# Attention B on the Vector engine: scheduling of the first query tile's key and query RMS-norm steps around its six rotary chunks

A Trainium2 kernel in raw Bass, reviewed for correctness before it was run.

## The reference

~~~python
import numpy as np
import jax
import jax.numpy as jnp
def _softmax(x, axis=-1):
    return jax.nn.softmax(x, axis=axis)
def _gelu(x):
    return jax.nn.gelu(x, approximate=True)
def _silu(x):
    return jax.nn.silu(x)
def _sigmoid(x):
    return jax.nn.sigmoid(x)
def _layernorm(x, axis=-1, eps=1e-05):
    m = jnp.mean(x, axis=axis, keepdims=True)
    v = jnp.var(x, axis=axis, keepdims=True)
    return (x - m) / jnp.sqrt(v + eps)
def _scatter_add(tgt, idx, src, axis=0):
    return tgt.at[idx].add(src)
def _segment_sum(src, seg, n):
    return jax.ops.segment_sum(src, seg, n)
kernel_name = 'mk_hybrid_d1_jaxref_r8_a47c65'
def setup_inputs(seed: int=0):
    np.random.seed(seed)
    _w = jnp.asarray
    def _L0_attn_a_setup():
        import jax, jax.numpy as jnp
        import numpy as np
        B, S, H = (4, 256, 256)
        key = jax.random.key(seed)
        k1, k2, k3 = jax.random.split(key, 3)
        xav_qkv = float(np.sqrt(6.0 / (H + 3 * H)))
        xav_out = float(np.sqrt(6.0 / (H + H)))
        return {'hidden_states': jax.random.normal(k1, (B, S, H), dtype=jnp.float32), 'w_qkv': jax.random.uniform(k2, (3 * H, H), minval=-xav_qkv, maxval=xav_qkv, dtype=jnp.float32), 'b_qkv': jnp.zeros((3 * H,), dtype=jnp.float32), 'w_out': jax.random.uniform(k3, (H, H), minval=-xav_out, maxval=xav_out, dtype=jnp.float32), 'b_out': jnp.zeros((H,), dtype=jnp.float32)}
    _L0_attn_a_in = _L0_attn_a_setup()
    def _L0_attn_b_setup():
        import jax, jax.numpy as jnp
        import numpy as np
        ROPE_BASE = 10000.0
        ROPE_SCALE = 1.0
        ATTN_SCALE = 0.08838834764831845
        WINDOW = 128
        EPS = 1e-06
        def rms_norm(x, scale):
            var = jnp.mean(jnp.square(x), axis=-1, keepdims=True)
            return x * jax.lax.rsqrt(var + EPS) * scale
        def apply_rope(x, positions):
            H = x.shape[-1]
            frac = jnp.arange(0, H, 2, dtype=jnp.float32) / H
            timescale = ROPE_BASE ** frac
            sinusoid = positions[..., None].astype(jnp.float32) / timescale
            sinusoid = sinusoid / ROPE_SCALE
            sin = jnp.sin(sinusoid)[:, :, None, :]
            cos = jnp.cos(sinusoid)[:, :, None, :]
            x1, x2 = jnp.split(x, 2, axis=-1)
            return jnp.concatenate([x1 * cos - x2 * sin, x2 * cos + x1 * sin], axis=-1).astype(x.dtype)
        key = jax.random.key(seed)
        ks = jax.random.split(key, 4)
        B, T, D, N, K, H = (1, 512, 256, 16, 8, 128)
        return {'x': jax.random.normal(ks[0], (B, T, D), jnp.float32), 'q_kernel': jax.random.normal(ks[1], (N, D, H), jnp.float32) * D ** (-0.5), 'kv_kernel': jax.random.normal(ks[2], (2, K, D, H), jnp.float32) * D ** (-0.5), 'out_kernel': jax.random.normal(ks[3], (N, H, D), jnp.float32) * (N * H) ** (-0.5), 'q_norm_scale': jnp.ones((H,), jnp.float32), 'k_norm_scale': jnp.ones((H,), jnp.float32)}
    _L0_attn_b_in = _L0_attn_b_setup()
    def _L0_ffn_setup():
        import jax, jax.numpy as jnp
        import numpy as np
        TOP_K = 6
        CAP_FACTOR = 2
        def _moe_block(x2d, wg_router, w_gate, w_up, w_down, ws_gate, ws_up, ws_down):
            T, D = x2d.shape
            E = wg_router.shape[0]
            scores = jax.nn.softmax(x2d @ wg_router.T, axis=-1)
            topk_w, topk_idx = jax.lax.top_k(scores, TOP_K)
            topk_w = topk_w / (jnp.sum(topk_w, axis=-1, keepdims=True) + 1e-20)
            flat_idx = topk_idx.reshape(-1)
            oh = jax.nn.one_hot(flat_idx, E, dtype=jnp.int32)
            pos = jnp.cumsum(oh, axis=0) - 1
            pos_in_e = jnp.take_along_axis(pos, flat_idx[:, None], axis=1)[:, 0]
            C = CAP_FACTOR * (T * TOP_K // E)
            valid = pos_in_e < C
            safe_pos = jnp.where(valid, pos_in_e, 0)
            tok_id = jnp.repeat(jnp.arange(T), TOP_K)
            vmask = valid[:, None].astype(x2d.dtype)
            x_rep = x2d[tok_id] * vmask
            xe = jnp.zeros((E, C, D), x2d.dtype).at[flat_idx, safe_pos].add(x_rep)
            g = jnp.einsum('ecd,edf->ecf', xe, w_gate)
            u = jnp.einsum('ecd,edf->ecf', xe, w_up)
            ye = jnp.einsum('ecf,efd->ecd', jax.nn.silu(g) * u, w_down)
            y_tok = ye[flat_idx, safe_pos] * vmask
            y = jnp.sum(y_tok.reshape(T, TOP_K, D) * topk_w[..., None], axis=1)
            sh = jax.nn.silu(x2d @ ws_gate) * (x2d @ ws_up) @ ws_down
            return y + sh
        key = jax.random.key(seed)
        ks = jax.random.split(key, 9)
        B, S, D, F, E = (1, 256, 256, 176, 32)
        FS = F * 2
        s = 0.02
        return {'hidden_states': jax.random.normal(ks[0], (B, S, D), jnp.float32), 'wg_router': jax.random.normal(ks[1], (E, D), jnp.float32) * s, 'w_gate': jax.random.normal(ks[2], (E, D, F), jnp.float32) * s, 'w_up': jax.random.normal(ks[3], (E, D, F), jnp.float32) * s, 'w_down': jax.random.normal(ks[4], (E, F, D), jnp.float32) * s, 'ws_gate': jax.random.normal(ks[5], (D, FS), jnp.float32) * s, 'ws_up': jax.random.normal(ks[6], (D, FS), jnp.float32) * s, 'ws_down': jax.random.normal(ks[7], (FS, D), jnp.float32) * s}
    _L0_ffn_in = _L0_ffn_setup()
    _d = {'L0_attn_a_hidden_states': _L0_attn_a_in['hidden_states'], 'L0_attn_a_w_qkv': _L0_attn_a_in['w_qkv'], 'L0_attn_a_b_qkv': _L0_attn_a_in['b_qkv'], 'L0_attn_a_w_out': _L0_attn_a_in['w_out'], 'L0_attn_a_b_out': _L0_attn_a_in['b_out'], 'L0_attn_b_q_kernel': _L0_attn_b_in['q_kernel'], 'L0_attn_b_kv_kernel': _L0_attn_b_in['kv_kernel'], 'L0_attn_b_out_kernel': _L0_attn_b_in['out_kernel'], 'L0_attn_b_q_norm_scale': _L0_attn_b_in['q_norm_scale'], 'L0_attn_b_k_norm_scale': _L0_attn_b_in['k_norm_scale'], 'L0_ffn_wg_router': _L0_ffn_in['wg_router'], 'L0_ffn_w_gate': _L0_ffn_in['w_gate'], 'L0_ffn_w_up': _L0_ffn_in['w_up'], 'L0_ffn_w_down': _L0_ffn_in['w_down'], 'L0_ffn_ws_gate': _L0_ffn_in['ws_gate'], 'L0_ffn_ws_up': _L0_ffn_in['ws_up'], 'L0_ffn_ws_down': _L0_ffn_in['ws_down']}
    _x0 = _d['L0_attn_a_hidden_states']
    _d['L0_attn_a_hidden_states'] = jax.random.normal(jax.random.fold_in(jax.random.key(seed), 1), (2, 512, 256), dtype=_x0.dtype)
    del _x0
    return _d
def reference(L0_attn_a_hidden_states, L0_attn_a_w_qkv, L0_attn_a_b_qkv, L0_attn_a_w_out, L0_attn_a_b_out, L0_attn_b_q_kernel, L0_attn_b_kv_kernel, L0_attn_b_out_kernel, L0_attn_b_q_norm_scale, L0_attn_b_k_norm_scale, L0_ffn_wg_router, L0_ffn_w_gate, L0_ffn_w_up, L0_ffn_w_down, L0_ffn_ws_gate, L0_ffn_ws_up, L0_ffn_ws_down):
    def _L0_attn_a_ref(hidden_states, w_qkv, b_qkv, w_out, b_out):
        import jax, jax.numpy as jnp
        import numpy as np
        B, S, H = (4, 256, 256)
        Bc, Sc, Hc = hidden_states.shape
        scaling = jnp.sqrt(jnp.asarray(Hc, hidden_states.dtype))
        qkv = jnp.einsum('bsh,oh->bso', hidden_states, w_qkv) + b_qkv
        q, k, v = jnp.split(qkv, 3, axis=-1)
        scores = jnp.einsum('bqh,bkh->bqk', q, k) / scaling
        probs = jax.nn.softmax(scores, axis=-1)
        context = jnp.einsum('bqk,bkh->bqh', probs, v)
        out = jnp.einsum('bsh,oh->bso', context, w_out) + b_out
        return out
    def _L0_attn_b_ref(x, q_kernel, kv_kernel, out_kernel, q_norm_scale, k_norm_scale):
        import jax, jax.numpy as jnp
        import numpy as np
        ROPE_BASE = 10000.0
        ROPE_SCALE = 1.0
        ATTN_SCALE = 0.08838834764831845
        WINDOW = 128
        EPS = 1e-06
        def rms_norm(x, scale):
            var = jnp.mean(jnp.square(x), axis=-1, keepdims=True)
            return x * jax.lax.rsqrt(var + EPS) * scale
        def apply_rope(x, positions):
            H = x.shape[-1]
            frac = jnp.arange(0, H, 2, dtype=jnp.float32) / H
            timescale = ROPE_BASE ** frac
            sinusoid = positions[..., None].astype(jnp.float32) / timescale
            sinusoid = sinusoid / ROPE_SCALE
            sin = jnp.sin(sinusoid)[:, :, None, :]
            cos = jnp.cos(sinusoid)[:, :, None, :]
            x1, x2 = jnp.split(x, 2, axis=-1)
            return jnp.concatenate([x1 * cos - x2 * sin, x2 * cos + x1 * sin], axis=-1).astype(x.dtype)
        B, T, D = x.shape
        N, _, H = q_kernel.shape
        K = kv_kernel.shape[1]
        G = N // K
        q = jnp.einsum('btd,ndh->btnh', x, q_kernel)
        kv = jnp.einsum('bsd,ckdh->cbskh', x, kv_kernel)
        k, v = (kv[0], kv[1])
        q = rms_norm(q, q_norm_scale)
        k = rms_norm(k, k_norm_scale)
        positions = jnp.broadcast_to(jnp.arange(T)[None, :], (B, T))
        q = apply_rope(q, positions)
        k = apply_rope(k, positions)
        i = jnp.arange(T)[:, None]
        j = jnp.arange(T)[None, :]
        mask = (j <= i) & (i - j < WINDOW)
        qg = q.reshape(B, T, K, G, H)
        logits = jnp.einsum('btkgh,bskh->bkgts', qg * ATTN_SCALE, k)
        logits = jnp.where(mask[None, None, None], logits, jnp.finfo(logits.dtype).min)
        probs = jax.nn.softmax(logits, axis=-1)
        enc = jnp.einsum('bkgts,bskh->btkgh', probs, v).reshape(B, T, N, H)
        return jnp.einsum('btnh,nhd->btd', enc, out_kernel)
    def _L0_ffn_ref(hidden_states, wg_router, w_gate, w_up, w_down, ws_gate, ws_up, ws_down):
        import jax, jax.numpy as jnp
        import numpy as np
        TOP_K = 6
        CAP_FACTOR = 2
        def _moe_block(x2d, wg_router, w_gate, w_up, w_down, ws_gate, ws_up, ws_down):
            T, D = x2d.shape
            E = wg_router.shape[0]
            scores = jax.nn.softmax(x2d @ wg_router.T, axis=-1)
            topk_w, topk_idx = jax.lax.top_k(scores, TOP_K)
            topk_w = topk_w / (jnp.sum(topk_w, axis=-1, keepdims=True) + 1e-20)
            flat_idx = topk_idx.reshape(-1)
            oh = jax.nn.one_hot(flat_idx, E, dtype=jnp.int32)
            pos = jnp.cumsum(oh, axis=0) - 1
            pos_in_e = jnp.take_along_axis(pos, flat_idx[:, None], axis=1)[:, 0]
            C = CAP_FACTOR * (T * TOP_K // E)
            valid = pos_in_e < C
            safe_pos = jnp.where(valid, pos_in_e, 0)
            tok_id = jnp.repeat(jnp.arange(T), TOP_K)
            vmask = valid[:, None].astype(x2d.dtype)
            x_rep = x2d[tok_id] * vmask
            xe = jnp.zeros((E, C, D), x2d.dtype).at[flat_idx, safe_pos].add(x_rep)
            g = jnp.einsum('ecd,edf->ecf', xe, w_gate)
            u = jnp.einsum('ecd,edf->ecf', xe, w_up)
            ye = jnp.einsum('ecf,efd->ecd', jax.nn.silu(g) * u, w_down)
            y_tok = ye[flat_idx, safe_pos] * vmask
            y = jnp.sum(y_tok.reshape(T, TOP_K, D) * topk_w[..., None], axis=1)
            sh = jax.nn.silu(x2d @ ws_gate) * (x2d @ ws_up) @ ws_down
            return y + sh
        B, S, D = hidden_states.shape
        x2d = hidden_states.reshape(-1, D)
        out = _moe_block(x2d, wg_router, w_gate, w_up, w_down, ws_gate, ws_up, ws_down)
        return out.reshape(B, S, D)
    x = L0_attn_a_hidden_states
    x = x + _L0_attn_a_ref(_layernorm(x, axis=-1), L0_attn_a_w_qkv, L0_attn_a_b_qkv, L0_attn_a_w_out, L0_attn_a_b_out)
    x = x + _L0_ffn_ref(_layernorm(x, axis=-1), L0_ffn_wg_router, L0_ffn_w_gate, L0_ffn_w_up, L0_ffn_w_down, L0_ffn_ws_gate, L0_ffn_ws_up, L0_ffn_ws_down)
    x = x + _L0_attn_b_ref(_layernorm(x, axis=-1), L0_attn_b_q_kernel, L0_attn_b_kv_kernel, L0_attn_b_out_kernel, L0_attn_b_q_norm_scale, L0_attn_b_k_norm_scale)
    x = x + _L0_ffn_ref(_layernorm(x, axis=-1), L0_ffn_wg_router, L0_ffn_w_gate, L0_ffn_w_up, L0_ffn_w_down, L0_ffn_ws_gate, L0_ffn_ws_up, L0_ffn_ws_down)
    return x
_drawn_inputs = setup_inputs
def setup_inputs(seed=0):
    import zlib
    import numpy as np
    out = dict(_drawn_inputs(seed))
    spreads = {'L0_attn_a_b_qkv': (0.0, 0.1),
     'L0_attn_a_b_out': (0.0, 0.1),
     'L0_attn_b_q_norm_scale': (1.0, 0.57),
     'L0_attn_b_k_norm_scale': (1.0, 0.6)}
    factors = {'L0_ffn_wg_router': 5.714,
     'L0_ffn_w_gate': 5.085,
     'L0_ffn_w_up': 5.002,
     'L0_ffn_w_down': 5.002}
    for name, (base, spread) in spreads.items():
        noise = np.random.default_rng([zlib.crc32(name.encode()), seed]).standard_normal(out[name].shape)
        drawn = base * np.exp(spread * noise) if base else spread * noise
        out[name] = jnp.asarray(drawn.astype(out[name].dtype))
    for name, factor in factors.items():
        out[name] = (out[name] * factor).astype(out[name].dtype)
    return out
~~~

## The kernel before

This version passed the check below.

Parts that the change does not touch are left out, as marked.

~~~python
from contextlib import ExitStack
import concourse.bass as bass
import numpy as np
from concourse import mybir
ALU = mybir.AluOpType
ACT = mybir.ActivationFunctionType
F32 = mybir.dt.float32
F32R = mybir.dt.float32r
BF16 = mybir.dt.bfloat16
I32 = mybir.dt.int32
U16 = mybir.dt.uint16
U32 = mybir.dt.uint32
X = mybir.AxisListType.X
P = 128
D = 256
DC = D // P
TOK = 1024
TILES = TOK // P
BATCHES = 2
BT = TILES // BATCHES
SEQ = BT * P
E = 32
TOP_K = 6
F_EXP = 176
F_SH = 352
CAP = 2 * (TOK * TOP_K // E)
SLOTS = E * CAP
ST = 2
MAIN = ST * P
assert CAP == MAIN + P
MOST_FULL = min(E, (TOK * TOP_K) // (MAIN + 1))
CLEARED = 16 * (SLOTS // P // (2 * TOP_K) + -(-E // (2 * TOP_K)))
ROUNDS = (MOST_FULL + 7) // 8
F_HALF = F_EXP // 2
GU = 2 * F_EXP
EW = DC * GU + 2 * D
SHT = (F_SH + P - 1) // P
SW = 3 * D
LOGITS, PICKS, PLACES, FULL = range(1, 5)
NOWHERE = 1.0e6
NQ = 16
NKV = 8
HD = 128
WINDOW = 128
QKV_B = (NQ + 2 * NKV) * HD
WB = QKV_B - 4 * HD
CH = 4
K_CHUNKS = NKV // CH
Q_CHUNKS = NQ // CH
CHUNKS = 2 * K_CHUNKS + Q_CHUNKS
T_ORDER = [2, 3, 0, 1, 4, 5]
PLACE = [0, 1, 2, 3, 2, 3]
T_STEP = [3, 4, 4, 5, 6, 7]
SCALE_B = 0.08838834764831845
EPS_LN = 1e-5
EPS_RMS = 1e-6
MASKED = -1e30
OVER = 21504
STEPS_RSQRT = 12
STEPS_A = 2 * BT + STEPS_RSQRT + 2 * BT
STEPS_B = 2 * BT + STEPS_RSQRT + BT * (2 * STEPS_RSQRT + 1) + 3 * NKV * BT
RSQRT_MAGIC = float(0x5F3759DF)
# ... lines 63 to 70 left out
def program(nc, x_in, w_qkv_a, b_qkv_a, w_out_a, b_out_a, w_qkv_b, w_out_b, q_scale, k_scale, w_router,
            w_shared, w_gate_up, w_down, identity_in, before_in, rope_in, mask_in, slot_rows, expert_out, out):
    with ExitStack() as ctx:
        def sb(name, shape, dt=F32):
            return ctx.enter_context(nc.sbuf_tensor(name, shape, dt))
        def sem(name):
            return ctx.enter_context(nc.semaphore(name))
# ... lines 78 to 161 left out
        bank = [ctx.enter_context(nc.psum_tensor(f"bank{k}", [P, 512], F32)) for k in range(8)]
# ... lines 163 to 172 left out
        def phase(prefix, names):
            return {n: sem(f"{prefix}_{n}") for n in names.split()}
        a = phase("a", "step xn xnT xhi xlo whi wlo qk_mm qk v_mm v s_mm max exp p pt_mm pt ctx_mm ctx"
                       " o_mm x bias")
        f = [phase(f"f{k}", "step xn xnT xhi xlo route_mm routed exp whi wlo g_mm u_mm"
                            " silu hid hhi hlo d_mm raw0 raw1 dn0 dn1 y0 y1 yt_mm x sent dhi ewlo edlo in0 in1 t_mm thi"
                            " tlo gu_mm gate h ht_mm hthi htlo dn_mm copied out0 out1 got0 got1 x2")
             for k in range(2)]
        bb = phase("b", "step xn xnT xhi xlo whi wlo tab proj sq rotated sum rk rot krot t_mm t v"
                        " s_mm max exp p pt_mm pt e_mm e o_mm x")
        block = ctx.enter_context(nc.Block())
# ... lines 184 to 945 left out
        def attention_a_dve(dve):
# ... lines 947 to 949 left out
            with dve.Fori(0, BATCHES) as b:
                steps = Steps(dve, a["step"], b * STEPS_A)
                normalise(steps, BT * b, a["xn"])
                for c in range(DC):
# ... lines 954 to 992 left out
        def ffn_dve(dve, s, x_ready, x_count, tiles, between=None):
            steps = Steps(dve, s["step"])
            dve.wait_ge(x_ready, x_count)
            normalise(steps, 0, s["xn"], TILES)
# ... lines 997 to 1100 left out
            for u in range(2 * SHT):
                j, h = u // 2, u % 2
                dve.wait_ge(s["u_mm"], u + 1)
                dve.wait_ge(s["silu"], u + 1)
                if u >= 2:
                    dve.wait_ge(s["hhi"], u - 1)
                nc.vector.tensor_tensor(hid[:, h, :], gated[:, h, :], bank[5][:, :], ALU.mult) \
                    .then_inc(s["hid"], 1)
                dve.wait_ge(s["hhi"], u + 1)
                if u >= 2:
                    dve.wait_ge(s["d_mm"], u - 1)
                nc.vector.tensor_tensor(h_lo[:, h, :], hid[:, h, :], h_hi[:, h, :].bitcast(F32),
                                        ALU.subtract).then_inc(s["hlo"], 1)
                if h == 0 and 1 <= j < SHT - 1:
                    shared_weights(j + 1)
            for h in range(2):
                dve.wait_ge(s["d_mm"], 2 * (SHT - 1) + h + 1)
                nc.vector.tensor_copy(yT[:, 1, h * SEQ:(h + 1) * SEQ], bank[2 * h + 1][:, :]) \
                    .then_inc(s["y1"], 1)
            for k in range(TILES // 2):
                dve.wait_ge(s["yt_mm"], k + 1)
                xt = x_tok[:, 2 * k:2 * k + 2, :]
                nc.vector.tensor_tensor(xt, xt, split(bank[4 + k][:, :], 2), ALU.add).then_inc(s["x"], 1)
            def split_rows(k, par, early=False):
                e = 2 * k + par
                if not early:
                    dve.wait_ge(s["gu_mm"], ST * e - ST)
                for c in range(DC):
                    x = slice(c * MAIN, (c + 1) * MAIN)
                    dve.wait_ge(s["thi"], DC * e + c + 1)
                    nc.vector.tensor_tensor(xe_lo[:, par, x], bank[c][:, 0:MAIN], xe_hi[:, par, x].bitcast(F32),
                                            ALU.subtract).then_inc(s["tlo"], 1)
            def hidden(u, v, early=False):
                dve.wait_ge(s["gate"], u + 1)
                if not (early and v < 2):
                    dve.wait_ge(s["ht_mm"], u - 1)
                nc.vector.tensor_tensor(h_sb[:, v % 2, :], gate_sb[:, v % 2, :], bank[2 + v % 2][:, F_EXP:GU],
                                        ALU.mult).then_inc(s["h"], 1)
            def split_hidden(u, v, early=False):
                dve.wait_ge(s["hthi"], u + 1)
                if not (early and v < 2):
                    dve.wait_ge(s["dn_mm"], u - 1)
                nc.vector.tensor_tensor(he_lo[0:F_HALF, v % 2, :], bank[4 + v % 2][0:F_HALF, 0:2 * P],
                                        he_hi[0:F_HALF, v % 2, :].bitcast(F32), ALU.subtract) \
                    .then_inc(s["htlo"], 1)
            def split_down(k, par, early=False):
                e = 2 * k + par
                dve.wait_ge(s["dhi"], e + 1)
                if not early:
                    dve.wait_ge(s["dn_mm"], ST * e - ST)
                w = slice(DC * GU, EW)
                nc.vector.tensor_tensor(we_lo[0:F_HALF, par, w], raw[0:F_HALF, 1 - par, w],
                                        we_hi[0:F_HALF, par, w].bitcast(F32), ALU.subtract) \
                    .then_inc(s["edlo"], 1)
            def pair(k, early=False, end=False):
                for v in range(2 * ST):
                    par, m = v // ST, v % ST
                    u = 2 * ST * k + v
                    hidden(u, v, early)
                    if m == 0 and not (end and par):
                        split_rows(k + par, 1 - par, early and par == 0)
                    if not (early and v < 1):
                        split_hidden(u - 1, (v - 1) % (2 * ST), early)
                    if m == 1 and not (end and par):
                        split_down(k + par, 1 - par, early and par == 0)
            split_rows(0, 0, early=True)
            split_down(0, 0, early=True)
            pair(0, early=True)
            with dve.Fori(1, E // 2 - 1) as k:
                pair(k)
            pair(E // 2 - 1, end=True)
            split_hidden(ST * E - 1, 2 * ST - 1)
            count = dve.value_load(full_count[0:1, 0:1], min_val=1, max_val=MOST_FULL)
            with dve.Fori(0, count) as j:
                for c in range(DC):
                    x = slice(c * MAIN, c * MAIN + P)
                    dve.wait_ge(s["thi"], DC * j + (DC * E + c + 1))
                    nc.vector.tensor_tensor(xe_lo[:, 0, x], bank[c][:, 0:P], xe_hi[:, 0, x].bitcast(F32),
                                            ALU.subtract).then_inc(s["tlo"], 1)
                w = slice(DC * GU, EW)
                dve.wait_ge(s["dhi"], j + (E + 1))
                nc.vector.tensor_tensor(we_lo[0:F_HALF, 0, w], raw[0:F_HALF, 1, w],
                                        we_hi[0:F_HALF, 0, w].bitcast(F32), ALU.subtract).then_inc(s["edlo"], 1)
                dve.wait_ge(s["gate"], j + (ST * E + 1))
                nc.vector.tensor_tensor(h_sb[:, 0, :], gate_sb[:, 0, :], bank[2][:, F_EXP:GU], ALU.mult) \
                    .then_inc(s["h"], 1)
                dve.wait_ge(s["hthi"], j + (ST * E + 1))
                nc.vector.tensor_tensor(he_lo[0:F_HALF, 0, :], bank[4][0:F_HALF, 0:2 * P],
                                        he_hi[0:F_HALF, 0, :].bitcast(F32), ALU.subtract) \
                    .then_inc(s["htlo"], 1)
            steps.wait()
            for i in range(tiles):
                add_experts(dve, s, steps, i, picks[:, i % 2])
                if between and i < DC:
                    between(i)
        def split_weights_b(c):
            w_raw = split(w_raw_b, DC)
            nc.vector.wait_ge(bb["whi"], 2 * c + 2)
            part_hi = halves[:, 0, c * WB:(c + 1) * WB]
            nc.vector.tensor_tensor(halves[:, 1, c * WB:(c + 1) * WB], w_raw[:, c, 0:WB],
                                    part_hi.bitcast(F32), ALU.subtract).then_inc(bb["wlo"], 1)
            nc.vector.tensor_tensor(wb(1, c, CHUNKS - 1), w_raw[:, c, WB:QKV_B],
                                    wb(0, c, CHUNKS - 1).bitcast(F32), ALU.subtract).then_inc(bb["wlo"], 1)
        def attention_b_dve(dve):
            dve.wait_ge(bb["tab"], 4)
            KQ = K_CHUNKS + Q_CHUNKS
            with dve.Fori(0, BATCHES) as b:
                steps = Steps(dve, bb["step"], b * STEPS_B)
                dve.wait_ge(f[0]["x2"], BT * b + BT)
                normalise(steps, BT * b, bb["xn"])
                for c in range(DC):
                    dve.wait_ge(bb["xhi"], DC * b + c + 1)
                    nc.vector.tensor_tensor(xT_lo[:, c, 0:SEQ], bank[c][:, :], xT_hi[:, c, 0:SEQ].bitcast(F32),
                                            ALU.subtract).then_inc(bb["xlo"], 1)
                def residual(i):
                    dve.wait_ge(bb["o_mm"], NKV * (BT * b + i + 1))
                    xt = x_tok[:, bass.ds(BT * b + i, 1), :].rearrange("p o d -> p (o d)")
                    nc.vector.tensor_tensor(xt, xt, bank[4][:, 0:D], ALU.add).then_inc(bb["x"], 1)
                def rotate(i, c, newton):
                    n = KQ * i + c
                    tab = 2 if c < K_CHUNKS else 0
                    heads = split(bank[c % 2][:, :], CH)
                    dve.wait_ge(bb["sq"], KQ * BT * b + n + 1)
                    if n >= 2:
                        dve.wait_ge(bb["rot"], KQ * BT * b + n - 1)
                    cos = tables[:, tab, i, :].unsqueeze(1).to_broadcast([P, CH, HD])
                    nc.vector.tensor_tensor(rope_a[:, c % 2], heads, cos, ALU.mult)
                    newton()
                    for half in range(2):
                        to = slice(half * HD // 2, (half + 1) * HD // 2)
                        of = slice((1 - half) * HD // 2, (2 - half) * HD // 2)
                        sin = tables[:, tab + 1, i, to].unsqueeze(1).to_broadcast([P, CH, HD // 2])
                        last = nc.vector.tensor_tensor(rope_b[:, c % 2, :, to], heads[:, :, of], sin, ALU.mult)
                        if half == 0:
                            newton()
                    last.then_inc(bb["rotated"], 1)
                def sums(i, c):
                    dve.wait_ge(bb["sq"], KQ * (BT * b + i) + c + 1)
                    nc.vector.reduce_sum(ss[:, i % 2, c * CH:(c + 1) * CH], split(squares[:, c % 2, :], CH),
                                         axis=X).then_inc(bb["sum"], 1)
                def maximum(i, g, newton):
                    n = NKV * i + g
                    keys = slice(0 if i else P, 2 * P)
                    dve.wait_ge(bb["s_mm"], NKV * BT * b + n + 1)
                    nc.vector.memset(turn[:, :], 0.0)
                    for h in range(2):
                        of = slice(2 * P * h + (0 if i else P), 2 * P * (h + 1))
                        steps.did(nc.vector.tensor_tensor_reduce(
                            out=s_b[:, n % 2, h, keys], in0=bank[5 + n % 2][:, of],
                            in1=mask[:, :, :].rearrange("p k s -> p (k s)")[:, keys], scale=1.0, scalar=-3e38,
                            op0=ALU.add, op1=ALU.max, accum_out=mx[:, n % 4, h:h + 1]))
                        newton()
                    steps.wait()
                    nc.vector.scalar_tensor_tensor(nb[:, n % 4, :], mx[:, n % 4, :], -1.0,
                                                   rqs[:, i % 2, 2 * g:2 * g + 2], ALU.mult, ALU.mult) \
                        .then_inc(bb["max"], 1)
                def probabilities(i, g, newton):
                    n = NKV * i + g
                    keys = slice(0 if i else P, 2 * P)
                    dve.wait_ge(bb["exp"], NKV * BT * b + n + 1)
                    steps.did(nc.vector.reciprocal(rl[:, n % 4, :], lsum[:, n % 4, :]))
                    newton()
                    steps.wait()
                    for h in range(2):
                        last = nc.vector.tensor_scalar(p_b[:, n % 2, h, keys], p_b[:, n % 2, h, keys],
                                                       rl[:, n % 4, h:h + 1], None, ALU.mult)
                    last.then_inc(bb["p"], 1)
                    newton()
                class Norms:
                    def __init__(self, i):
                        self.i, self.k, self.keys, self.on = i, 0, True, False
                    def start(self, c):
                        if c in (K_CHUNKS - 1, KQ - 1):
                            self.on, self.k, self.keys = True, 0, c == K_CHUNKS - 1
                    def step(self):
                        if not self.on:
                            return
                        heads = slice(0, NKV) if self.keys else slice(NKV, NKV + NQ)
                        n = heads.stop - heads.start
                        if self.k == 0:
                            dve.wait_ge(bb["sum"], KQ * (BT * b + self.i) + (K_CHUNKS if self.keys else KQ))
                        if self.k < STEPS_RSQRT:
                            rsqrt_step(self.k, steps, ss[:, self.i % 2, heads], EPS_RMS, 1.0 / HD, n)
                        elif self.keys:
                            steps.wait()
                            nc.vector.tensor_copy(rk[:, self.i % 2, :], rstd[:, 0, 0:n]).then_inc(bb["rk"], 1)
                            self.on = False
                        else:
                            steps.wait()
                            steps.did(nc.vector.tensor_scalar(rqs[:, self.i % 2, :], rstd[:, 0, 0:n], SCALE_B,
                                                              None, ALU.mult))
                            self.on = False
                        self.k += 1
                    def finish(self):
                        while self.on:
                            self.step()
                norms = Norms(0)
                for c in range(KQ):
                    rotate(0, c, norms.step)
                    sums(0, c)
                    norms.start(c)
                    norms.finish()
                maximum(0, 0, norms.step)
                maximum(0, 1, norms.step)
                for i in range(BT):
                    norms = Norms(i + 1)
                    for g in range(NKV):
                        probabilities(i, g, norms.step)
                        if g + 2 < NKV:
                            maximum(i, g + 2, norms.step)
                        if g == K_CHUNKS + 1:
                            norms.finish()
                        if i + 1 < BT and g < KQ:
                            rotate(i + 1, g, norms.step)
                            sums(i + 1, g)
                            norms.start(g)
                        else:
                            for _ in range(3):
                                norms.step()
                    norms.finish()
                    if i + 1 < BT:
                        maximum(i + 1, 0, norms.step)
                        maximum(i + 1, 1, norms.step)
                    if i:
                        residual(i - 1)
                residual(BT - 1)
                assert steps.n == STEPS_B, steps.n
        @block.vector
        def _(dve):
            attention_a_dve(dve)
            ffn_dve(dve, f[0], a["x"], 2 * BATCHES, BT, split_weights_b)
            attention_b_dve(dve)
            ffn_dve(dve, f[1], bb["x"], TILES, TILES)
        def fetch(s, i, picks):
            for k in range(TOP_K):
                nc.gpsimd.indirect_dma_start(
                    out=picks[:, k, :], out_offset=None, in_=expert_out,
                    in_offset=bass.IndirectOffsetOnAxis(ap=slot_ids[:, i, k:k + 1], axis=0),
                    bounds_check=SLOTS - 1, oob_is_err=False).then_inc((s["got0"], s["got1"])[i % 2], 16)
        def add_late_experts(i, steps):
            nc.gpsimd.wait_ge((f[0]["got0"], f[0]["got1"])[i % 2], 16 * TOP_K * (i // 2 + 1))
            weights = slot_gate[:, i, :].unsqueeze(2).to_broadcast([P, TOP_K, D])
            steps.did(nc.gpsimd.tensor_tensor(late_picks, late_picks, weights, ALU.mult))
            for n, of in ((3, 3), (1, 1), (1, 2)):
                steps.wait()
                steps.did(nc.gpsimd.tensor_tensor(late_picks[:, 0:n, :], late_picks[:, 0:n, :],
                                                  late_picks[:, of:of + n, :], ALU.add))
            steps.wait()
            nc.gpsimd.tensor_tensor(x_tok[:, i, :], x_tok[:, i, :], late_picks[:, 0, :], ALU.add) \
                .then_inc(f[0]["x2"], 1)
        def make_tables(pool):
            pool.wait_ge(rope_loaded, 16 * 7)
            pool.wait_ge(f[0]["hlo"], 2 * SHT)
            for k in range(4):
                nc.gpsimd.tensor_tensor(tables[:, k], rope_raw[:, k % 2],
                                        scales_raw[:, k, :].unsqueeze(1).to_broadcast([P, BT, HD]), ALU.mult) \
                    .then_inc(bb["tab"], 1)
        def ffn_pool(pool, s, tiles, between=None):
            pool.wait_ge(s["routed"], PLACES)
            for i in range(TILES):
                for k in range(TOP_K):
                    nc.gpsimd.indirect_dma_start(
                        out=slot_rows, out_offset=bass.IndirectOffsetOnAxis(ap=slot_ids[:, i, k:k + 1], axis=0),
                        in_=xn[:, i, :], in_offset=None, bounds_check=SLOTS - 1, oob_is_err=False) \
                        .then_inc(s["sent"], 16)
            def split_gate_up(k, par, early=False):
                e = 2 * k + par
                pool.wait_ge(s["whi"], e + SHT + 1)
                if not early:
                    pool.wait_ge(s["gu_mm"], ST * e - ST)
                w = slice(0, DC * GU)
                nc.gpsimd.tensor_tensor(we_lo[:, par, w], raw[:, 1 - par, w], we_hi[:, par, w].bitcast(F32),
                                        ALU.subtract).then_inc(s["ewlo"], 1)
            for par in range(2):
                split_gate_up(0, par, early=True)
            if between:
                between(pool)
            with pool.Fori(1, E // 2) as k:
                for par in range(2):
                    split_gate_up(k, par)
            pool.wait_ge(s["routed"], FULL)
            count = pool.value_load(full_count[0:1, 0:1], min_val=1, max_val=MOST_FULL)
            with pool.Fori(0, count) as j:
                pool.wait_ge(s["whi"], j + (E + SHT + 1))
                pool.wait_ge(s["gu_mm"], j + ST * E)
                w = slice(0, DC * GU)
                nc.gpsimd.tensor_tensor(we_lo[:, 0, w], raw[:, 1, w], we_hi[:, 0, w].bitcast(F32),
                                        ALU.subtract).then_inc(s["ewlo"], 1)
            pool.wait_ge(s["raw1"], 16 * count + 16 * (E // 2 + 2))
            pool.wait_ge(s["dn0"], 16 * count + 16 * (E // 2 + 1))
            pool.wait_ge(s["in0"], 16 * count + 16 * (E // 2 + 1))
            pool.wait_ge(s["out0"], 16 * count + 16 * (E // 2))
            pool.wait_ge(s["out1"], 16 * (E // 2))
            nc.gpsimd.tensor_tensor(pool_turn[:, :], expert_ids[:, 0:1], expert_ids[:, 0:1],
                                    ALU.add)
            for i in range(tiles):
                if i >= 2:
                    pool.wait_ge(s["x2"], i - 1)
                fetch(s, i, picks[:, i % 2])
        @block.gpsimd
        def _(pool):
            nc.gpsimd.iota(expert_ids[:, :], pattern=[[1, E]], base=0, channel_multiplier=0,
                           allow_small_or_imprecise_dtypes=True).then_inc(made, 1)
            nc.gpsimd.memset(zeros, 0.0).then_inc(made, 1)
            nc.gpsimd.memset(raw[:, :, SW:EW], 0.0).then_inc(made, 1)
            pool.wait_ge(wo_a_loaded, 32)
            with pool.Fori(0, BATCHES) as b:
                pool.wait_ge(a["xn"], BT * b + BT)
                xt = x_tok[:, bass.ds(BT * b, BT), :]
                nc.gpsimd.tensor_tensor(xt, xt, b_out_sb.unsqueeze(1).to_broadcast([P, BT, D]), ALU.add) \
                    .then_inc(a["bias"], 1)
            pool.wait_ge(cleared, CLEARED)
            ffn_pool(pool, f[0], BT, make_tables)
            KQ = K_CHUNKS + Q_CHUNKS
            steps = Steps(pool, added)
            for b in range(BATCHES):
                for i in range(BT):
                    if b == 0:
                        pool.wait_ge(f[0]["x2"], BT + i if i else BT - 1)
                        fetch(f[0], BT + i, late_picks)
                    for c in range(KQ):
                        n = KQ * (BT * b + i) + c
                        pool.wait_ge(bb["rotated"], n + 1)
                        if c >= 4:
                            pool.wait_ge(bb["t_mm"], KQ * (BT * b + i) + T_ORDER.index(c - 2) + 1)
                        elif i:
                            last = c if c < K_CHUNKS else c + 2
                            pool.wait_ge(bb["t_mm"], KQ * (BT * b + i - 1) + T_ORDER.index(last) + 1)
                        nc.gpsimd.tensor_tensor(roped[PLACE[c]], rope_a[:, c % 2], rope_b[:, c % 2],
                                                ALU.add).then_inc(bb["rot"], 1)
                        if c == K_CHUNKS:
                            pool.wait_ge(bb["rk"], BT * b + i + 1)
                            pool.wait_ge(bb["rot"], n)
                            for k in range(K_CHUNKS):
                                nc.gpsimd.tensor_tensor(roped[k], roped[k],
                                                        spread(rk[:, i % 2, k * CH:(k + 1) * CH], HD),
                                                        ALU.mult).then_inc(bb["krot"], 1)
                    if b == 0:
                        pool.wait_ge(f[0]["x2"], BT + i)
                        add_late_experts(BT + i, steps)
            ffn_pool(pool, f[1], TILES)
def constants():
    one = np.uint16(0x3F80)
    identity = np.eye(P, dtype=np.float32)
    before = np.stack([np.triu(np.full((P, P), one), 1), np.full((P, P), one)], 1)
    frac = np.arange(0, HD, 2, dtype=np.float32) / HD
    angle = np.arange(SEQ, dtype=np.float32)[:, None] / np.float32(10000.0) ** frac
    cos, sin = np.cos(angle), np.sin(angle)
    rope = np.stack([np.concatenate([cos, cos], 1), np.concatenate([-sin, sin], 1)])
    rope = np.ascontiguousarray(rope.reshape(2, BT, P, HD).transpose(2, 0, 1, 3)).astype(np.float32)
    q, s = np.arange(P)[:, None], np.arange(P)[None, :]
    mask = np.stack([np.where(s > q, 0, MASKED), np.where(s <= q, 0, MASKED)], 1).astype(np.float32)
    return identity, before, rope, mask
def kernel(L0_attn_a_hidden_states, L0_attn_a_w_qkv, L0_attn_a_b_qkv, L0_attn_a_w_out, L0_attn_a_b_out,
           L0_attn_b_q_kernel, L0_attn_b_kv_kernel, L0_attn_b_out_kernel, L0_attn_b_q_norm_scale,
           L0_attn_b_k_norm_scale, L0_ffn_wg_router, L0_ffn_w_gate, L0_ffn_w_up, L0_ffn_w_down,
           L0_ffn_ws_gate, L0_ffn_ws_up, L0_ffn_ws_down):
    import concourse.bacc as bacc
    from concourse.bass_utils import run_bass_kernel_spmd
    def arr(t):
        return np.asarray(t)
    x = arr(L0_attn_a_hidden_states)
    kv = arr(L0_attn_b_kv_kernel)
    w_qkv_b = np.concatenate([kv[0], arr(L0_attn_b_q_kernel), kv[1]])
    w_qkv_b = w_qkv_b.transpose(1, 0, 2).reshape(DC, P, QKV_B).transpose(1, 0, 2)
    pad = SHT * P - F_SH
    def hidden_tiles(w):
        w = np.pad(arr(w), ((0, 0), (0, pad)))
        return w.reshape(DC, P, SHT, P).transpose(2, 1, 0, 3).reshape(SHT, P, D)
    w_shared = np.concatenate([hidden_tiles(L0_ffn_ws_gate), hidden_tiles(L0_ffn_ws_up),
                               np.pad(arr(L0_ffn_ws_down), ((0, pad), (0, 0))).reshape(SHT, P, D)], 2)
    w_gate_up = np.concatenate([arr(L0_ffn_w_gate), arr(L0_ffn_w_up)], 2)
    w_gate_up = w_gate_up.reshape(E, DC, P, GU).transpose(0, 2, 1, 3).reshape(E, P, DC * GU)
    w_down = arr(L0_ffn_w_down).reshape(E, 2, F_HALF, D).transpose(0, 2, 1, 3).reshape(E, F_HALF, 2 * D)
    identity, before, rope, mask = constants()
    arrays = {
        "x": x.reshape(TOK, D),
        "w_qkv_a": arr(L0_attn_a_w_qkv).T,
        "b_qkv_a": arr(L0_attn_a_b_qkv).reshape(6, P).T,
        "w_out_a": arr(L0_attn_a_w_out).T,
        "b_out_a": arr(L0_attn_a_b_out),
        "w_qkv_b": w_qkv_b,
        "w_out_b": arr(L0_attn_b_out_kernel),
        "q_scale": arr(L0_attn_b_q_norm_scale),
        "k_scale": arr(L0_attn_b_k_norm_scale),
        "w_router": arr(L0_ffn_wg_router).T,
        "w_shared": w_shared,
        "w_gate_up": w_gate_up,
        "w_down": w_down,
        "identity": identity,
        "before": before,
        "rope": rope,
        "mask": mask,
    }
    arrays = {f"in_{n}": np.ascontiguousarray(v) for n, v in arrays.items()}
    nc = bacc.Bacc("TRN2", target_bir_lowering=False, num_devices=1)
    args = [nc.dram_tensor(n, v.shape, mybir.dt.from_np(v.dtype), kind="ExternalInput").ap()
            for n, v in arrays.items()]
    out = nc.dram_tensor("out_x", (TOK, D), F32, kind="ExternalOutput").ap()
    slot_rows, expert_out = (nc.dram_tensor(n, (SLOTS, D), F32, kind="Internal").ap()
                             for n in ("slot_rows", "expert_out"))
    program(nc, *args, slot_rows, expert_out, out)
# ... lines 1503 to 1505 left out
~~~

## The change

The first tile of each batch ran its thirteen key-norm steps in one serial burst right after the second chunk. This version spreads them over the later chunks, as the steady-state loop does for the next tile: two steps inside each `rotate` and one after each `sums`. The key norm is finished after the last chunk, and the query norm is then started and completed before the first `maximum`. The Vector engine should then spend less time waiting between dependent reciprocal-square-root steps.

~~~diff
--- before.py
+++ after.py
@@ -1297,10 +1297,13 @@
                 norms = Norms(0)
                 for c in range(KQ):
                     rotate(0, c, norms.step)
                     sums(0, c)
+                    norms.step()
+                    if c == KQ - 1:
+                        norms.finish()
                     norms.start(c)
-                    norms.finish()
+                norms.finish()
                 maximum(0, 0, norms.step)
                 maximum(0, 1, norms.step)
                 for i in range(BT):
                     norms = Norms(i + 1)
~~~

## The check

The check is the build for the chip, then a run in the instruction-level simulator with its race detector on. The run must end, and the outputs must be finite and agree with the reference within bounds. The ways it can end:

A. it passes
B. a data race: two accesses to the same memory (SBUF, PSUM or DRAM) that nothing orders, a PSUM bank conflict among them
C. a semaphore race: a wait that different increments can meet, or an increment or clear that is not ordered with a wait and can change what the wait sees
D. deadlock or hang: instructions wait on each other for ever, whether the build finds the cycle, the simulator stops, or the run times out
E. NaN or inf turns up in an output or on the way
F. wrong values: finite, but they differ from the reference by more than the check allows
G. a read of memory that was never written or still holds another tile's data, or an access out of bounds
H. the build refuses the kernel: no space, an operand or instruction that the hardware rules do not allow, or a check of the builder such as low-precision accumulation
I. the chip stops the program with an error

## The review, before the run

**Arithmetic of the steps.** `KQ` is 6 and `K_CHUNKS` is 2. `start(1)` arms the key norm and `start(5)` arms the query norm. Each norm takes 13 calls: 12 of `rsqrt_step`, then a final call. For keys, that final call is the `tensor_copy` into `rk` that carries `.then_inc(bb["rk"], 1)`. Every chunk now supplies three calls, two in `rotate` and one after `sums`.

- Chunks 0 and 1: `on` is False, so nothing runs.
- Chunk 2 runs k = 0..2, chunk 3 runs 3..5, chunk 4 runs 6..8.
- Chunk 5 runs 9..11, and `norms.finish()` then runs k = 12 and raises `rk`.

So `rk` first rises after all of `rotate(0, 5, ...)` and `sums(0, 5)`. Before the change it rose at the end of chunk 1.

**Who waits for `rk`.** In its chunk loop Pool adds `rope_a` and `rope_b`, incrementing `rot` once per chunk. At `c == K_CHUNKS` it then executes `pool.wait_ge(bb["rk"], BT * b + i + 1)`. Pool is one in-order stream, so its chunk 3 addition comes after that wait.

**What the Vector engine needs from Pool.** `rotate` double-buffers `rope_a` and `rope_b` by `c % 2`. From n = 2 on it waits with `dve.wait_ge(bb["rot"], KQ * BT * b + n - 1)`. With b = 0, i = 0:

| Vector chunk | `rot` needed | supplied by |
|---|---|---|
| 2 | 1 | Pool chunk 0 |
| 3 | 2 | Pool chunk 1 |
| 4 | 3 | Pool chunk 2 |
| 5 | 4 | Pool chunk 3 |

Pool finishes its chunk 2 addition, so `rot` = 3, then stops for `rk >= 1`. The Vector engine gets through chunk 4, with k = 0..8 done, and stops at chunk 5 for `rot >= 4`. That value needs Pool chunk 3, behind the `rk` wait. `rk` needs k = 12, which lies behind the `rot` wait. Neither can move.

In the code shown, the only increment of `rot` is Pool's add and the only increment of `rk` is the copy in `Norms.step`. No third engine appears able to break the cycle. It closes on the first trip of the batch loop.

**Why the steady state survives.** For tile i + 1, `maximum` and `probabilities` supply extra steps, and `if g == K_CHUNKS + 1: norms.finish()` raises `rk` before `rotate(i + 1, 3, ...)`. The new prologue puts its forced finish at `KQ - 1`, after the rotate. It would have to come no later than just before `rotate(0, 5, ...)`.

**Checked and found safe.**
- Step count: both norms still run all their steps, so `assert steps.n == STEPS_B` holds at build time.
- `rstd` scratch: the key norm ends before `start(5)` re-arms it for the queries.
- `ss`: key steps read heads 0..7, while `sums(0, 2..5)` write heads 8..23, so the columns are disjoint. `sum >= 2` is met before k = 0.
- `rqs`: the trailing `norms.finish()` completes it before `maximum(0, 0, ...)`.
- `rope_a`/`rope_b` reuse is still guarded by `rot`; that guard is one half of the cycle.
- Shapes, dtypes and formulas are unchanged, so numerics are not at issue.

A race report before the stop is unlikely, since the same interleaving of steps with `rotate` and `sums` already runs in the steady-state loop. The build should also succeed, since operands and allocations are untouched.

**Least trusted place:** the `if c == KQ - 1: norms.finish()` in the prologue, against Pool's `rk` wait at chunk 2 and `rotate`'s `rot` wait at n = 5.

Chances: A 3%, B 1%, C 1%, D 93%, E 0.5%, F 0.5%, G 0.5%, H 0.5%, I 0%.

Forecast: D

## The result

The version deadlocked.

~~~text
DeadlockException: Deadlock detected!
simulate(): machine quiescent with 19 timeline(s) still parked — deadlock:
  core 0 I-1408: parked on DeviceAcquire { device: Engine { engine: PE, component: WAIT_STAGE }, role: OTHER, parts: DeviceParts { mask: 65535, mode: 0 } }
  core 0 I-1408: parked on SemWait { wait: SyncWait { sync_type: semaphore, id: 236, ant_name: Some("b_rotated"), wait_mode: sem_ge_reg, wait_value: None, wait_reg: Some("PE_tmp_1404") }, receive_overhead_ns: 29 }
  core 0 I-1409: parked on DeviceAcquire { device: Engine { engine: PE, component: WAIT_STAGE }, role: OTHER, parts: DeviceParts { mask: 65535, mode: 0 } }
  core 0 I-1410: parked on DeviceAcquire { device: Engine { engine: PE, component: WAIT_STAGE }, role: OTHER, parts: DeviceParts { mask: 65535, mode: 0 } }
  core 0 I-1411: parked on DeviceAcquire { device: Engine { engine: PE, component: WAIT_STAGE }, role: OTHER, parts: DeviceParts { mask: 65535, mode: 0 } }
  core 0 I-1412: parked on DeviceAcquire { device: Engine { engine: PE, component: WAIT_STAGE }, role: OTHER, parts: DeviceParts { mask: 65535, mode: 0 } }
  core 0 I-1413: parked on DeviceAcquire { device: Engine { engine: PE, component: WAIT_STAGE }, role: OTHER, parts: DeviceParts { mask: 65535, mode: 0 } }
  core 0 I-298: parked on SemWait { wait: SyncWait { sync_type: semaphore, id: 178, ant_name: Some("f0_x2"), wait_mode: sem_ge_imm, wait_value: Some(8), wait_reg: None }, receive_overhead_ns: 0 }
  core 0 I-3712: parked on SemWait { wait: SyncWait { sync_type: semaphore, id: 234, ant_name: Some("b_proj"), wait_mode: sem_ge_reg, wait_value: None, wait_reg: Some("Activation_tmp_3709") }, receive_overhead_ns: 8 }
  core 0 I-5591: parked on SemWait { wait: SyncWait { sync_type: semaphore, id: 239, ant_name: Some("b_rot"), wait_mode: sem_ge_reg, wait_value: None, wait_reg: Some("DVE_tmp_5541") }, receive_overhead_ns: 7 }
  core 0 I-5593: parked on DeviceAcquire { device: Engine { engine: DVE, component: WAIT_STAGE }, role: OTHER, parts: DeviceParts { mask: 65535, mode: 0 } }
  core 0 I-7585: parked on SemWait { wait: SyncWait { sync_type: semaphore, id: 238, ant_name: Some("b_rk"), wait_mode: sem_ge_imm, wait_value: Some(1), wait_reg: None }, receive_overhead_ns: 8 }
  core 0 I-8290: parked on DeviceAcquire { device: Engine { engine: PE, component: WAIT_STAGE }, role: OTHER, parts: DeviceParts { mask: 65535, mode: 0 } }
  core 0 I-8322: parked on DeviceAcquire { device: Engine { engine: Activation, component: WAIT_STAGE }, role: OTHER, parts: DeviceParts { mask: 65535, mode: 0 } }
  Core 0: PL waits for DVE, DVE waits for PL.
[cut]
~~~

## The repair

A later version passed the same check. Against the failing version:

~~~diff
--- before.py
+++ after.py
@@ -1292,19 +1292,20 @@
                             self.on = False
                         self.k += 1
                     def finish(self):
                         while self.on:
                             self.step()
                 norms = Norms(0)
                 for c in range(KQ):
                     rotate(0, c, norms.step)
                     sums(0, c)
-                    norms.step()
+                    for _ in range(3):
+                        norms.step()
                     if c == KQ - 1:
                         norms.finish()
                     norms.start(c)
                 norms.finish()
                 maximum(0, 0, norms.step)
                 maximum(0, 1, norms.step)
                 for i in range(BT):
                     norms = Norms(i + 1)
                     for g in range(NKV):
~~~

## Why

**The lines.** The diff drops the unconditional `norms.finish()` after `norms.start(c)`. It adds one `norms.step()` per chunk and a forced finish under `if c == KQ - 1:`. The key norm is armed by `norms.start(1)`, at the end of chunk 1. It takes 13 calls: twelve of `rsqrt_step`, then the `tensor_copy` that carries `.then_inc(bb["rk"], 1)`. With two calls inside `rotate` and one after `sums`, chunks 2 to 4 make nine calls (k = 0..8). The copy is k = 12 and runs only in chunk 5's forced finish.

**Code order on the Vector engine, first trip of the batch loop:**
1. Chunk 4 ends, with k = 8 done.
2. `rotate(0, 5, ...)` begins. At n = 5 it executes `dve.wait_ge(bb["rot"], KQ * BT * b + n - 1)`, which asks for 4.
3. Behind that wait stand k = 9 and 10 in `rotate`, k = 11 after `sums`, and k = 12, which raises `rk`.

**Code order on Pool, b = 0, i = 0:**
1. The additions of chunks 0, 1 and 2 bring `rot` to 3.
2. Still in chunk 2, `pool.wait_ge(bb["rk"], BT * b + i + 1)` asks for 1.
3. Behind that wait stands chunk 3's addition, which would bring `rot` to 4.

Each wait therefore stands in front of the increment that the other one needs. The earlier waits in `rotate`, for 1, 2 and 3 at chunks 2, 3 and 4, are met, so chunk 5 is where the Vector engine stops. Before the change, `rk` rose at the end of chunk 1, ahead of all this.

**The message agrees.** I-7585 is parked on `b_rk` with `wait_value: Some(1)`, which in Pool's unrolled loop is only b = 0, i = 0. I-5591 is parked on `b_rot`, and its register is a DVE one. The summary reads "PL waits for DVE, DVE waits for PL." The waits on `b_rotated` (PE) and `b_proj` (Activation) fit engines starved by the stopped chunk pipeline. Of the increments of `f0_x2` that I-298 needs, the last four come from Pool's `add_late_experts`, behind the stalled wait.

**The repair.** `for _ in range(3):` around `norms.step()` makes five calls per chunk. Chunk 2 runs k = 0..4 and chunk 3 runs 5..9. Chunk 4 runs 10 and 11 in `rotate` and 12 after `sums`, so `rk` rises before `rotate(0, 5, ...)` waits. Pool passes, adds chunk 3, and `rot` reaches 4. This breaks the cycle itself and silences nothing, and the repaired version passed the check. The diff holds nothing else.

Three is the smallest number that works by this count. Two calls after `sums` would give 12 by the end of chunk 4 and leave the copy behind the wait (not run). The untouched `if c == KQ - 1:` finish now finds the key norm already off. Moving that finish to just before `rotate(0, 5, ...)` should also break the cycle (not run).

**Not settled.** The register value behind I-5591 is not printed, so chunk 5 and the value 4 come from counting. The code of PE and Activation is left out, and so is the owner of I-298.

## On a chip

The same hang is to be expected on a chip: the cycle lies between two engines' in-order streams and two semaphores, and no timing can satisfy either wait. This rests on the code and on the Trainium skill page "Debugging Trainium Hangs", which lists unsatisfiable semaphore waits as a cause of kernel hangs; no chip run is shown.

## The review in hindsight

The review was right. The deciding step was its table of the `rot` value each Vector chunk needs against the Pool chunk that supplies it, read with the fact that Pool's chunk 3 addition "comes after that wait". It then placed the copy at k = 12 behind chunk 5's `rot` wait, so both waits and both increments stood in code order before the cycle was claimed.

The run confirmed the two semaphores and the first trip. The remark that the finish "would have to come no later than just before `rotate(0, 5, ...)`" matches what the repair achieves by the end of chunk 4.

No real flaw stands out. Comparing with the steady state, where `norms.finish()` runs at `g == K_CHUNKS + 1`, was the useful cross-check: it showed which property the new prologue had lost.

## What to carry to other kernels

When work that ends in a semaphore increment is spread over later loop trips, find the exact trip on which the increment now issues. Then list every wait that the same engine executes before it, with its number. For each such wait, follow the supplying engine's stream and see whether it must first pass a wait on the delayed increment. A total step count that still matches, like `assert steps.n == STEPS_B` here, says nothing about that order.
